# A change to a kernel

A Trainium2 kernel in raw Bass for eight cores. Each change is traced through the code before it is run; then its result is given, and at the end why.

## The inputs

From the reference program:

~~~python
kernel_name = 'mk_vit_tower_d1_tok_img768_r4_cf57db'
~~~

The reference program's inputs, by name, type and shape, before any split over the cores:

~~~text
x: float32 [32, 96, 96, 3]
L0_tok_W: float32 [768, 192]
L0_tok_b: float32 [192]
L0_tok_emb_table: float32 [38, 192]
L0_attn_w_qkv: float32 [576, 192]
L0_attn_w_proj: float32 [192, 192]
L0_attn_b_proj: float32 [192]
L0_ffn_ln1_g: float32 [192]
L0_ffn_ln1_b: float32 [192]
L0_ffn_in_proj_w: float32 [576, 192]
L0_ffn_in_proj_b: float32 [576]
L0_ffn_out_proj_w: float32 [192, 192]
L0_ffn_out_proj_b: float32 [192]
L0_ffn_ln2_g: float32 [192]
L0_ffn_ln2_b: float32 [192]
L0_ffn_router_w: float32 [8, 192]
L0_ffn_router_b: float32 [8]
L0_ffn_w1: float32 [8, 192, 768]
L0_ffn_b1: float32 [8, 768]
L0_ffn_w2: float32 [8, 768, 192]
L0_ffn_b2: float32 [8, 192]
~~~

## The kernel

This version passes the check below. Parts that the changes do not touch are left out, as marked.

~~~python
from contextlib import ExitStack
import numpy as np
import concourse.bass as bass
from concourse import mybir
F32 = mybir.dt.float32
ALU = mybir.AluOpType
ACT = mybir.ActivationFunctionType
AX = mybir.AxisListType
CORES, IMAGES, GRID, PATCH, D = 8, 32, 6, 16, 192
OWN = IMAGES // CORES
OTHERS = IMAGES - OWN
NPATCH = GRID * GRID
TOK = NPATCH + 1
S = TOK + 1
PADS = 64 - TOK
PD = PATCH * PATCH * 3
PC = PD // 128
PIECES = 3
KB = D // 2
OT = 2
PER = OWN // OT
OR = PER * S
XT = 8
XR = OTHERS * NPATCH // XT
TILES = OT + XT
TILE_ROWS = [OR] * OT + [XR] * XT
OWN_COLS = OWN * S
TR = PER * TOK
MC = OWN * TOK
COLS = OWN_COLS + OTHERS * NPATCH
H, DH = 12, 16
HU = 3
NU = H // HU
NG = NU // 2
R = HU * S
UW = 64
UNITS = IMAGES * NU
ITERS = 6
NP = H // 2
HG = H // 4
HP = 128
ALPHA = float(min(np.roots([1.0, 7.0, 15.0, 13.0]).real))
BETA = 7.0 + ALPHA
SHIFT = 13.0 / ALPHA / BETA
STEP = 0.25 * ALPHA * BETA
GROUPS = 4
E, DFF = 8, 768
FC = DFF // 128
EU = E * FC
RING = 12
H_BANKS = 6
FIRST_BLOCK = 8
BLOCKS = [range(0, FIRST_BLOCK)] + [range(j, min(j + H_BANKS, EU)) for j in range(FIRST_BLOCK, EU, H_BANKS)]
KC = D // 64
OUT_ROWS = [slice(0, 32), slice(32, TOK)]
def hidden_bank(j):
    return j % 4 if j < FIRST_BLOCK else (j - FIRST_BLOCK) % H_BANKS
SPREAD = 3
WARM_UP = 7
PE_LEAD = 109
FILL = {(0, 3): 3, (1, 3): 2, (0, 9): 7, (1, 9): 2, (0, 10): 2, (1, 12): 3}
GELU_FILL = 6
LATE = [(0, 11), (1, 11), (1, 12)]
EPS = 1e-5
SCALE = DH ** -0.5
ROOT = float(np.float32(np.sqrt(PADS)))
BIG = 3.0e38
CHUNK_TILES = 2
CHUNK_IMAGES = CHUNK_TILES * XR // NPATCH
CHUNKS = [(0, OWN, 0, OT)] + [(OWN + i * CHUNK_IMAGES, CHUNK_IMAGES, OT + i * CHUNK_TILES, CHUNK_TILES)
                              for i in range(XT // CHUNK_TILES)]
HALVES = 2
KEY_IMAGES = OWN + 2 * CHUNK_IMAGES
def key_image(img):
    return img if img < OWN else OWN + (img - OWN) % (2 * CHUNK_IMAGES)
HALF_ROWS = [slice(0, 64), slice(64, 128)]
BATCHES = [(0, OWN, g, 0) for g in range(NG)]
for chunk in range(1, len(CHUNKS)):
    first = CHUNKS[chunk][0]
    for i, n in ((0, OWN), (OWN, CHUNK_IMAGES - OWN)):
        BATCHES += [(first + i, n, g, chunk) for g in range(NG)]
def last_batch(chunk):
    return max(b for b, batch in enumerate(BATCHES) if batch[3] == chunk)
BATCH_UNITS = [n * HALVES for _, n, _, _ in BATCHES]
UNIT0 = [sum(BATCH_UNITS[:b]) for b in range(len(BATCHES))]
OWN_UNITS = OWN * NU
PAIRS = len(BATCHES) // NG
SUM_ROWS = 64 + HU * PAIRS
SUM_COLS = max(BATCH_UNITS) * S
C_ID = 0
C_SHIFT = C_ID + 128
C_W = C_SHIFT + S
C_HEAD = C_W + 1
C_ONE = C_HEAD + HU
C_HALF = C_ONE + 128
C_STACK = C_HALF + 1
C_SEL = C_STACK + 64
C_COLS = C_SEL + 64 + HU * (PAIRS - 1)
def build(nc, pat_own, pat_oth, w_tok, pos, b_tok, consts, wqk1, wv1, wproj1, bproj1, wqk2, bq2, bk2, wv2, bv2,
          wproj2, bproj2, affine, affine2, router, b_router, w1, w2, b1, b2, pick, out):
    with ExitStack() as ctx:
        embedding = ExitStack()
        scoring = ExitStack()
        def sb(name, shape, stack=ctx):
            return stack.enter_context(nc.sbuf_tensor(f"{name}_sb", shape, F32))
        def sem(name):
            return ctx.enter_context(nc.semaphore(name))
        def sems(name, n):
            return [sem(f"{name}{i}") for i in range(n)]
# ... lines 110 to 116 left out
        X = [sb(f"x_{s}", [128, NP, S]) for s in range(OWN)]
        V = [sb(f"v_{s}", [128, NP, S]) for s in range(OWN)]
        W = [sb(f"w_{s}", [128, NP, S]) for s in range(OWN)]
        gall = [sb(f"gall_{s}", [128, NP, S]) for s in range(OWN)]
        at = sb("at", [64 + S, OWN, H, S])
        ht = sb("ht", [128, RING, MC])
# ... lines 123 to 206 left out
        vs = sb("vs", [64 + S, OT, D])
        ubd = sb("ubd", [128, OWN, NP, 2 * DH])
        red = sb("red", [R, 2])
        diag, fin = sb("diag", [R, 2, R]), sb("fin", [128, 3])
        cinv = sb("cinv", [128, 1])
        idle = sb("idle", [128, 256])
        warm = sb("warm", [1, 1])
        ps = ctx.enter_context(nc.psum_tensor("ps", [128, 8, 512], F32))
# ... lines 215 to 217 left out
        u_bank = [sc_bank[0], sc_bank[1], qk_bank[0], cs_bank]
        inv_bank = [bank[0], bank[1], bank[4], qk_bank[1]]
        spread_max = bank[4][:, 256:512]
        chain_bank = [bank[0:4], bank[4:8]]
        def at2_bank(t, s):
            return chain_bank[t][(0, 3)[s % PER]]
        pair_bank = [ps[:, 2:4, :], ps[:, 6:8, :]]
        spread_bank = [bank[2], bank[5], bank[6]]
        h_bank, y_bank, out_bank = [bank[i] for i in (0, 1, 3, 4, 2, 5)], bank[7], [bank[4], bank[0]]
        tok_in, consts_in, pos_in = sems("tok_in", PIECES), sem("consts_in"), sems("pos_in", 2)
        patches_in = sems("patches_in", OT + XT)
        qk1_in, attn1_in, attn2_in, moe_in, w1_in, w2_in = (sem("qk1_in"), sem("attn1_in"), sem("attn2_in"), sem("moe_in"),
                                                           sem("w1_in"), sem("w2_in"))
        out_done = sem("out_done")
        idle_ready = sem("idle_ready")
        pos_ready, zeroed, zeroed2, cls_done = sems("pos_ready", 2), sem("zeroed"), sem("zeroed2"), sem("cls_done")
        dve_step = sem("dve_step")
        var2_done, veps2_done, rstd2_done = sems("var2_done", OT), sems("veps2_done", OT), sems("rstd2_done", OT)
        vepsu_done, rstdu_done = sems("vepsu_done", OT), sems("rstdu_done", OT)
        var_done, veps_done, rstd_done = sem("var_done"), sem("veps_done"), sem("rstd_done")
        emb_ps, h_done, xn_done, xt_ps, xt_sb = sem("emb_ps"), sem("h_done"), sem("xn_done"), sem("xt_ps"), sem("xt_sb")
        qk_ps, qk_sb = sem("qk_ps"), sem("qk_sb")
        sc_ps, sub_done, exp_done, rz_done, en_done, cs_ps = (sem("sc_ps"), sem("sub_done"), sem("exp_done"), sem("rz_done"),
                                                              sem("en_done"), sem("cs_ps"))
        an_done, at_ps, at_sb, gram_ps, gram_sb = sem("an_done"), sem("at_ps"), sem("at_sb"), sem("gram_ps"), sem("gram_sb")
        v_ps, v_sb, u_ps, u_sb = sem("v_ps"), sem("v_sb"), sem("u_ps"), sem("u_sb")
        diag_done, spread_ps, cinv_done = sem("diag_done"), sem("spread_ps"), sem("cinv_done")
        x_done, x_seen, half_ps, r_done, vw_done = (sems("x_done", OWN), sems("x_seen", OWN), sems("half_ps", OWN),
                                                    sems("r_done", OWN), sems("vw_done", OWN))
        zeroed3 = sem("zeroed3")
        bias_ps, bias_sb = sem("bias_ps"), sem("bias_sb")
        nt_ps, nt_sb, proj_ps = sem("nt_ps"), sem("nt_sb"), sem("proj_ps")
        hown_b, h2_done, u_done, ub_done, xn2_done = sem("hown_b"), sem("h2_done"), sem("u_done"), sem("ub_done"), sem("xn2_done")
        x2_ps, x2_sb, qk2_ps, qk2_sb0, qk2_sb1 = sem("x2_ps"), sem("x2_sb"), sem("qk2_ps"), sem("qk2_sb0"), sem("qk2_sb1")
        v2_ps, v2_sb = sems("v2_ps", OT), sem("v2_sb")
        sc2_ps, sub2_done, exp2_done, an2_done = sem("sc2_ps"), sem("sub2_done"), sem("exp2_done"), sem("an2_done")
        at2_ps, at2_sb, ot_ps, ot_sb, mix_ps = (sem("at2_ps"), sems("at2_sb", PER), sem("ot_ps"),
                                                          sem("ot_sb"), sem("mix_ps"))
        xp_done, xm_n, xm_ps, xm_sb, router_ps, lsh_done, pe8_done = (sem("xp_done"), sem("xm_n"), sem("xm_ps"), sem("xm_sb"),
                                                                      sem("router_ps"), sem("lsh_done"), sem("pe8_done"))
        cmb_done, cmbt_ps, cmbt_sb, cb_ps, cb_sb0, cb_sb1 = (sem("cmb_done"), sem("cmbt_ps"), sem("cmbt_sb"), sem("cb_ps"),
                                                             sem("cb_sb0"), sem("cb_sb1"))
        h_ps, gelu_done, hc_done, down_done, yt_sb, yo_ps, outs_done = (
            sem("h_ps"), sem("gelu_done"), sem("hc_done"), sem("down_done"), sems("yt_sb", OT), sem("yo_ps"),
            sem("outs_done"))
        hacc_done = sem("hacc_done")
        cmbt_zero, warm_done, v2_end, yt_zero = sem("cmbt_zero"), sem("warm_done"), sem("v2_end"), sem("yt_zero")
        block = ctx.enter_context(nc.Block())
        GROUP_PIECES = HALVES + HU
        QK_PIECES = NG * GROUP_PIECES
        class Steps:
            def __init__(self, eng, sem_):
                self.eng, self.sem, self.n = eng, sem_, 0
            def done(self, ins):
                self.n += 1
                ins.then_inc(self.sem, 1)
            def wait(self):
                self.eng.wait_ge(self.sem, self.n)
        def tokens(ap):
            return ap.rearrange("p (s n) -> p s n", n=S)[:, :, 0:TOK]
        def token_cols(t):
            return slice(t * TR, (t + 1) * TR)
        def cols(i):
            return slice(i * OR, (i + 1) * OR) if i < OT else slice(OWN_COLS + (i - OT) * XR, OWN_COLS + (i - OT + 1) * XR)
        def wide(ap, n):
            return ap.unsqueeze(2).to_broadcast([ap.shape[0], ap.shape[1], n])
        def pairs(b):
            return b[0:HP, 0:NP * S].rearrange("p (a n) -> p a n", n=S)
        def images_of(t):
            return range(t * PER, (t + 1) * PER)
        def unit_view(b, n, w=S):
            return b[0:R, 0:n * w].rearrange("p (a n) -> p a n", n=w)
        PE_ORDER = ("E0 E1 E2 T0 W4 E3 T1 Q0 T2 E4 T3 S0 Q1 E5 S1 T4 E6 S2 T5 M0 Q2 M1 E7 S3 T6 E8 S4 T7 M2 "
                    "Q3 M3 E9 S5 T8 S6 T9 M4 Q4 C0 B14 C1 C2 A0 B15 B16 B17 A1 M5 V0 V1 G0 G1 M6 G2 M7 M8 G3").split()
        DVE_ORDER = ("F0 F1 B0 F2 B1 F3 B2 B3 F4 S0 S1 B4 N0 N1 F5 S2 S3 B5 N2 N3 F6 S4 S5 B6 N4 N5 F7 S6 S7 B7 N6 N7 F8 S8 S9 "
                     "B8 N8 N9 F9 S10 S11 B9 N10 S12 S13 N11 A0 N12 N13 S14 S15 S16 S17 N14 N15 N16 N17").split()
        ACT_ORDER = ("T0 T1 Q0 T2 T3 X0 X1 Q1 T4 X2 X3 T5 X4 X5 Q2 T6 X6 X7 T7 X8 X9 Q3 T8 X10 X11 T9 X12 X13 Q4 X14 A0 "
                     "X15 A1 X16 X17 V0 G0 G1 G2 G3").split()
        POOL_ORDER = "R2 R3 R4 C0 N0 N1 R5 N2 N3 R6 N4 N5 R7 N6 N7 R8 N8 N9 R9 N10 N11 N12 N13 H0 H1 N14 N15 N16 N17".split()
        SEQUENCE = [("I", t, k) for k in range(2 * ITERS) for t in range(OT)]
        SEQUENCE += [("C", 0, 0), ("C", 0, 1), ("C", 1, 0), ("C", 1, 1)]
        for k in range(2, 11):
            SEQUENCE += [("C", 0, k), ("C", 1, k)]
        def spread_copy(copy, i):
            n = min(SPREAD, E - i * SPREAD)
            return copy(cb[:, i * SPREAD:i * SPREAD + n, :],
                        spread_bank[i][:, 0:n * MC].rearrange("p (e n) -> p e n", e=n))
        def out_features(copy, t):
            return copy(yt[:, :, t * OR:(t + 1) * OR].rearrange("p c (s n) -> p c s n", n=S)[:, :, :, 0:TOK],
                        y_bank[:, 0:KC * MC].rearrange("p (c s n) -> p c s n", c=KC, n=TOK)[:, :, t * PER:(t + 1) * PER, :])
        def run_sequence(inverse, chain):
            for kind, t, k in SEQUENCE:
                if kind == "I":
                    inverse(t, k)
                else:
                    chain(t, k)
        def run_experts(units, down, chain):
            for n, block_units in enumerate(BLOCKS):
                units(block_units)
                if n == 0:
                    for t, k in LATE:
                        chain(t, k)
                elif down:
                    down(BLOCKS[n - 1])
            if down:
                down(BLOCKS[-1])
        def run(order, steps):
            for step in order:
                steps[step[0]](int(step[1:]))
        @block.sync
        def _(sp):
# ... lines 329 to 357 left out
            for e in range(E):
                sp.dma_start(w1t[:, e, :, :, :], w1[e]).then_inc(w1_in, 16)
            sp.wait_ge(cs_ps, len(BATCHES))
            for e in range(E):
                if e == 0:
                    for s in range(OWN):
                        sp.wait_ge(half_ps[s], 2 * ITERS)
                elif e % 2 == 0:
                    sp.wait_ge((h2_done, x2_ps, sc2_ps)[e // 2 - 1], OT)
                sp.dma_start(w2t[:, e, :], w2[e]).then_inc(w2_in, 16)
            for t in range(OT):
                sp.wait_ge(outs_done, t + 1)
                for rows in OUT_ROWS:
                    sp.dma_start(out[t * PER, rows, :], outs[rows, t, :]).then_inc(out_done, 16)
            sp.wait_ge(out_done, 16 * OWN * len(OUT_ROWS))
        QK1_IN, ATTN1_IN, ATTN2_IN, MOE_IN = 16 * 2, 16 * 4, 16 * 10, 16 * 6
        @block.tensor
        def _(pe):
            mm = nc.tensor.matmul
            def tr(dst, src, n):
                return nc.tensor.transpose(dst, src, ident[0:n, 0:n])
            def keep_busy(free_bank, n):
                for _ in range(n):
                    mm(free_bank[:, 0:128], idle[:, 0:128], idle[:, 0:128], start=True, stop=True)
            def fill(free_bank, n):
                for _ in range(n):
                    mm(free_bank[:, 0:256], idle[:, 0:128], idle[:, 0:256], start=True, stop=True)
            def clear(b):
                mm(b[:, 0:NP * S], idle[:, 0:128], idle[:, 0:NP * S], start=True, stop=True)
            for _ in range(PE_LEAD):
                pe.nop(nofuse=True)
            pe.wait_ge(idle_ready, 1)
            for b in at_bank:
                fill(b[:, NP * S:], 1)
            def embed(i):
                if i > 0:
                    pe.wait_ge(patches_in[i], 16)
                if i >= 2:
                    pe.wait_ge(h_done, i - 1)
                m = TILE_ROWS[i]
                for k in range(PC):
                    if i == 0 and k % (PC // PIECES) == 0:
                        pe.wait_ge(tok_in[k // (PC // PIECES)], 32)
                    src = pt_own[:, i, k, :] if i < OT else pt_oth[:, i - OT, k, :]
                    last = mm(emb_bank[i % 2][0:m, 0:D], src, wtok[:, k, :], start=(k == 0), stop=(k == PC - 1))
                last.then_inc(emb_ps, 1)
            def turn(i):
                if i == 0:
                    pe.wait_ge(consts_in, 16)
                pe.wait_ge(xn_done, i + 1)
                if i >= 1:
                    pe.wait_ge(xt_sb, i)
                m = TILE_ROWS[i]
                tr(tr_bank[0:KB, 0:m], xn[0:m, i % 2, 0:KB], m)
                tr(tr_bank[0:KB, 128:128 + m], xn[0:m, i % 2, KB:D], m).then_inc(xt_ps, 1)
            def qk(chunk):
                first, n, t0, nt_ = CHUNKS[chunk]
                cs = slice(cols(t0).start, cols(t0 + nt_ - 1).stop)
                width = cs.stop - cs.start
                if chunk == 0:
                    pe.wait_ge(qk1_in, QK1_IN)
                pe.wait_ge(xt_sb, t0 + nt_)
                for g in range(NG):
                    if chunk >= 1:
                        pe.wait_ge(qk_sb, (chunk - 1) * QK_PIECES + (g + 1) * GROUP_PIECES)
                    for kind in range(2):
                        dst = qk_bank[g][:, kind * width:(kind + 1) * width]
                        mm(dst, wqk[0][0][:, 2 * g + kind, :], xt[:, 0, cs], start=True, stop=False)
                        last = mm(dst, wqk[0][1][:, 2 * g + kind, :], xt[:, 1, cs], start=False, stop=True)
                    last.then_inc(qk_ps, 1)
            def batch_scores(b):
                g = b % NG
                img, n, _, chunk = BATCHES[b]
                pe.wait_ge(qk_sb, QK_PIECES * chunk + GROUP_PIECES * (g + 1))
                if b == 2:
                    pe.wait_ge(cls_done, 2 * NG)
                if b >= 2:
                    pe.wait_ge(sub_done, b - 1)
                for i in range(n):
                    c = i * HALVES * S
                    last = mm(sc_bank[g][0:R, c:c + HALVES * S], qm[:, g, img + i, :, :].rearrange("p h n -> p (h n)"),
                              kt[:, g, key_image(img + i), :, :].rearrange("p k n -> p (k n)"), start=True, stop=True)
                last.then_inc(sc_ps, 1)
            def scores(pair):
                for g in range(NG):
                    batch_scores(NG * pair + g)
            def sums(pair):
                pe.wait_ge(en_done, NG * (pair + 1))
                for g, rows in enumerate(HALF_ROWS):
                    b = NG * pair + g
                    n = BATCH_UNITS[b]
                    mm(cs_bank[rows, 0:n * S], sel[pair], ex[:, UNIT0[b]:UNIT0[b] + n, :].rearrange("p u n -> p (u n)"),
                       start=(pair == 0), stop=(pair == PAIRS - 1)).then_inc(cs_ps, 1)
            def clear_inverse(s):
                if s == 0:
                    pe.wait_ge(h_done, TILES)
                if s == 2:
                    pe.wait_ge(xt_sb, TILES)
                if s == 3:
                    pe.wait_ge(qk_sb, QK_PIECES * len(CHUNKS))
                clear(inv_bank[s])
            def own_rows(s):
                return slice(s % PER * 64, s % PER * 64 + S)
            def own_at(pair):
                pe.wait_ge(an_done, 2)
                for t in range(NU):
                    for s in range(pair * PER, (pair + 1) * PER):
                        last = mm(at_bank[pair][own_rows(s), t * R:(t + 1) * R], an[:, s, t, :], ident[0:R, 0:R],
                                  start=True, stop=True)
                last.then_inc(at_ps, 1)
            def own_v(pair):
                if pair == 0:
                    pe.wait_ge(attn1_in, ATTN1_IN)
                    pe.wait_ge(qk_sb, QK_PIECES * (len(CHUNKS) - 1) + GROUP_PIECES)
                for k in range(2):
                    for s in range(pair * PER, (pair + 1) * PER):
                        last = mm(qk_bank[0][own_rows(s), pair * D:(pair + 1) * D], xt[:, k, s * S:(s + 1) * S], wv[0][k][:, :],
                                  start=(k == 0), stop=(k == 1))
                last.then_inc(v_ps, 1)
            def own_gram(s):
                pe.wait_ge(at_sb, 1 if s == 0 else OT)
                if s >= 2:
                    pe.wait_ge(gram_sb, s - 1)
                for h in range(H):
                    p, rows = h // 2, slice(h % 2 * 64, h % 2 * 64 + S)
                    last = mm(emb_bank[s % 2][rows, p * S:(p + 1) * S], at[own_rows(s), s // PER, h, :],
                              at[own_rows(s), s // PER, h, :], start=True, stop=True)
                last.then_inc(gram_ps, 1)
            def own_u(s):
                if s < 2:
                    pe.wait_ge(sub_done, len(BATCHES) - 1 + s)
                if s == 0:
                    pe.wait_ge(v_sb, 1)
                for h in range(H):
                    p, rows = h // 2, slice(h % 2 * 64, h % 2 * 64 + S)
                    last = mm(u_bank[s][rows, p * DH:(p + 1) * DH], at[own_rows(s), s // PER, h, :], vs[own_rows(s), s // PER, h * DH:(h + 1) * DH],
                              start=True, stop=True)
                last.then_inc(u_ps, 1)
            run(PE_ORDER, {"W": lambda n: fill(cs_bank, n), "E": embed, "T": turn, "Q": qk, "S": scores, "M": sums, "A": own_at, "G": own_gram, "V": own_v,
                           "C": clear_inverse, "B": batch_scores})
            pe.wait_ge(sub_done, len(BATCHES))
            fill(sc_bank[1], 1)
            pe.wait_ge(diag_done, 2)
            mm(spread_max[:, 0:2 * R], ones[0:R, :], diag[:, :, :].rearrange("p a n -> p (a n)"), start=True, stop=True)\
                .then_inc(spread_ps, 1)
            for s in range(PER):
                own_u(s)
            clear_inverse(OWN - 1)
            def taken(sem_, n):
                pe.wait_ge(sem_, n)
                pe.sem_inc(sem_, -n)
            def products(s, left, right, seen=None):
                for h in range(H):
                    p, half, rows = h // 2, HALF_ROWS[h % 2], slice(h % 2 * 64, h % 2 * 64 + S)
                    last = mm(inv_bank[s][rows, p * S:(p + 1) * S], left[half, p, :], right[half, p, :], start=True, stop=True)
                    if h == 0 and seen:
                        last.then_inc(seen, 1)
                last.then_inc(half_ps[s], 1)
            def square(s):
                taken(x_done[s], 1)
                products(s, X[s], X[s], x_seen[s])
            def multiply(s):
                taken(vw_done[s], 2)
                products(s, V[s], W[s])
            def project(src, l, t, dst):
                n = (NG, HG)[l]
                for g in range(n):
                    last = mm(dst, src[:, t, g, :], wproj[l][:, g, :], start=(g == 0), stop=(g == n - 1))
                return last
            def features(t, dst):
                tr(dst[0:KB, 0:OR], xn2[:, t, 0:KB], OR)
                return tr(dst[0:KB, OR:2 * OR], xn2[:, t, KB:D], OR)
            def values2(t, i):
                tok = slice((t * PER + i) * S, (t * PER + i + 1) * S)
                dst = chain_bank[t][1][0:S, i * D:(i + 1) * D]
                mm(dst, x2[0][:, tok], wv[1][0][:, :], start=True, stop=False)
                mm(dst, x2[1][:, tok], wv[1][1][:, :], start=False, stop=True).then_inc(v2_ps[t], 1)
            def chain(t, k):
                C = chain_bank[t]
                tok = slice(t * OR, (t + 1) * OR)
                images = range(t * PER, (t + 1) * PER)
                if k == 0:
# ... lines 540 to 542 left out
                    for s in images:
                        for p in range(NP):
                            g, j = p // 3, p % 3
                            c = g * OR + s % PER * S
                            last = mm(C[0][j * 32:(j + 1) * 32, c:c + S], ubd[0:64 + S, s, p, :], X[s][0:64 + S, p, :], start=True, stop=True)
                    last.then_inc(nt_ps, 1)
                    if t == 0:
# ... lines 550 to 554 left out
                if k == 1 and t == 1:
                    pe.wait_ge(attn2_in, ATTN2_IN)
                    for g in range(HG):
                        last = mm(C[2][0:OR, 0:D], bv[:, g, :], wproj[1][:, g, :], start=(g == 0), stop=(g == HG - 1))
                    last.then_inc(bias_ps, 1)
                if k == 3:
                    pe.wait_ge(xn2_done, t + 1)
                    features(t, C[0]).then_inc(x2_ps, 1)
                if k == 4:
# ... lines 564 to 566 left out
                    for g in range(NG):
                        if t == 1 and g == 0:
                            pe.wait_ge(bias_sb, 1)
                        for kind in range(2):
                            dst = C[2 + g][:, kind * OR:(kind + 1) * OR]
                            mm(dst, wqk[1][0][:, 2 * g + kind, :], x2[0][:, tok], start=True, stop=False)
                            last = mm(dst, wqk[1][1][:, 2 * g + kind, :], x2[1][:, tok], start=False, stop=True)
                        last.then_inc(qk2_ps, 1)
                if k == 5:
                    for g, ready in enumerate((qk2_sb0, qk2_sb1)):
# ... lines 577 to 579 left out
                        for s in images:
                            c = s % PER * HALVES * S
                            last = mm(C[2 + g][0:R, c:c + HALVES * S], qm2[:, g, s, :, :].rearrange("p h n -> p (h n)"),
                                      kt2[:, g, s, :, :].rearrange("p k n -> p (k n)"), start=True, stop=True)
                    last.then_inc(sc2_ps, 1)
                    if t == OT - 1:
# ... lines 586 to 593 left out
                if k == 7:
# ... lines 595 to 599 left out
                    for s in images:
                        for h in range(H):
                            c = h // 4 * OR + s % PER * S
                            last = mm(C[2][h % 4 * 32:(h % 4 + 1) * 32, c:c + S], v2[0:TOK, s, h * DH:h * DH + 32], at[0:TOK, s, h, :],
                                      start=True, stop=True)
                    last.then_inc(ot_ps, 1)
                if k == 8:
# ... lines 607 to 613 left out
                if k == 10:
# ... lines 615 to 617 left out
                    for c in range(KC):
                        last = mm(C[2][0:TR, 0:E], xm[0:64, c, token_cols(t)], wr[:, c, :], start=(c == 0), stop=(c == KC - 1))
                    last.then_inc(router_ps, 1)
                if k == 11:
                    pe.wait_ge(cmb_done, t + 1)
                    tr(C[2][0:E, 0:TR], cmb[0:TR, t, :], TR).then_inc(cmbt_ps, 1)
                if k == 12:
                    pe.wait_ge(cmbt_sb, OT)
                    for e in range(E):
                        i = e % SPREAD * MC
                        last = mm(spread_bank[e // SPREAD][:, i:i + MC], pickt[:, e, :], cmbt[:, :], start=True, stop=True)
                        if e % SPREAD == SPREAD - 1 or e == E - 1:
                            last.then_inc(cb_ps, 1)
            def hidden(units):
                for j in range(units.start, units.stop, 2):
# ... lines 633 to 640 left out
                    elif j >= 4:
                        pe.wait_ge(gelu_done, j + 2 - (4 if j < FIRST_BLOCK + 4 else H_BANKS))
                    for c in range(KC):
                        for i, rows in enumerate(HALF_ROWS):
                            last = mm(h_bank[hidden_bank(j + i)][:, 0:MC], w1t[rows, e, f // 2, c, :], xm[rows, c, :],
                                      start=(c == 0), stop=(c == KC - 1))
                            if c == KC - 1:
                                last.then_inc(h_ps, 1)
            def down(units):
                if units.start == 0:
                    pe.wait_ge(w2_in, 16 * E)
                    for c in range(KC):
                        mm(y_bank[0:64, c * MC:(c + 1) * MC], b2t[:, c * 64:(c + 1) * 64], cmbt[:, :],
                           start=(c == 0), stop=False)
                for j in range(units.start, units.stop, 2):
                    pe.wait_ge(hc_done, j + 2)
                    for c in range(KC):
                        for i, rows in enumerate(HALF_ROWS):
                            e, f = (j + i) // FC, (j + i) % FC
                            last = mm(y_bank[rows, c * MC:(c + 1) * MC], w2t[:, e, f * D + c * 64:f * D + (c + 1) * 64],
                                      ht[:, (j + i) % RING, :], start=(j == 0 and i == 1 and c == 0), stop=(j + 2 == EU and c == KC - 1))
                            if c == KC - 1:
# ... lines 663 to 668 left out
            def busy_chain(t, k):
                keep_busy(y_bank if k > 9 else bank[3], FILL.get((t, k), 0))
                chain(t, k)
            run_sequence(lambda t, k: None, busy_chain)
            run_experts(hidden, down, busy_chain)
            for t in range(OT):
                pe.wait_ge(yt_sb[t], 1)
                tok = slice(t * OR, (t + 1) * OR)
                for c in range(KC):
                    last = mm(out_bank[t][0:OR, c * 64:(c + 1) * 64], yt[:, c, tok], stack, start=True, stop=True)
                last.then_inc(yo_ps, 1)
        @block.scalar
        def _(act):
            def copy(dst, src, scale=1.0):
                return nc.scalar.activation(dst, src, ACT.Copy, scale=scale)
            def turned(i):
                act.wait_ge(xt_ps, i + 1)
                m = TILE_ROWS[i]
                copy(xt[:, :, cols(i)], tr_bank[0:KB, 0:256].rearrange("p (k n) -> p k n", k=2)[:, :, 0:m]).then_inc(xt_sb, 1)
            def qk(chunk):
                first, n, _, _ = CHUNKS[chunk]
                toks = (0, S) if chunk == 0 else (1, TOK)
                width = n * (toks[1] - toks[0])
                if chunk == 0:
# ... lines 693 to 696 left out
                for g in range(NG):
                    act.wait_ge(qk_ps, chunk * NG + g + 1)
                    keys, queries = [qk_bank[g][:, i * width:(i + 1) * width].rearrange("p (b n) -> p b n", b=n) for i in range(2)]
                    for half, rows in enumerate(HALF_ROWS):
                        place = key_image(first)
                        copy(kt[rows, g, place:place + n, half, toks[0]:toks[1]], keys[rows]).then_inc(qk_sb, 1)
                    for h in range(HU):
                        copy(qm[:, g, first:first + n, h, toks[0]:toks[1]], queries, head[h]).then_inc(qk_sb, 1)
            def exp(b):
                act.wait_ge(sub_done, b + 1)
                part = ex[:, UNIT0[b]:UNIT0[b] + BATCH_UNITS[b], :]
                nc.scalar.activation(part, part, ACT.Exp, scale=SCALE).then_inc(exp_done, 1)
            def own_at(pair):
                act.wait_ge(at_ps, pair + 1)
                copy(at[0:64 + S, pair, :, :], at_bank[pair][0:64 + S, 0:H * S].rearrange("p (h n) -> p h n", n=S)).then_inc(at_sb, 1)
            def own_v(_):
                act.wait_ge(v_ps, OT)
                copy(vs[:, :, :], qk_bank[0][0:64 + S, 0:OT * D].rearrange("p (s n) -> p s n", s=OT)).then_inc(v_sb, 1)
            def own_g(s):
                act.wait_ge(gram_ps, s + 1)
                copy(gall[s][0:HP, :, :], pairs(emb_bank[s % 2])).then_inc(gram_sb, 1)
            def own_u(s):
                if s == 0:
                    act.wait_ge(zeroed3, 1)
                act.wait_ge(u_ps, s + 1)
                for h in range(2):
                    rows = slice(h * 64, h * 64 + S)
                    copy(ubd[rows, s, :, h * DH:(h + 1) * DH],
                         u_bank[s][rows, 0:NP * DH].rearrange("p (a n) -> p a n", n=DH)).then_inc(u_sb, 1)
            run(ACT_ORDER, {"T": turned, "Q": qk, "X": exp, "A": own_at, "V": own_v, "G": own_g})
            def inverse(t, k):
                if t == k == 0:
                    act.wait_ge(cinv_done, 1)
                    act.wait_ge(gram_sb, OWN)
                    for s in (1, 3):
                        copy(X[s][0:HP, :, :], gall[s][0:HP, :, :], cinv[0:HP, :]).then_inc(x_done[s], 1)
                    for s in range(PER):
                        own_u(s)
                if k % 2 == 1:
                    for s in images_of(t):
                        act.wait_ge(half_ps[s], k + 1)
                        copy(X[s][0:HP, :, :], pairs(inv_bank[s]), STEP).then_inc(x_done[s], 1)
            def affine_out(dst, src, c, done):
                nc.scalar.activation(dst, src, ACT.Identity, bias=aff[:, c + 1:c + 2], scale=aff[:, c:c + 1]).then_inc(done, 1)
            def chain(t, k):
                C = chain_bank[t]
                tok = slice(t * OR, (t + 1) * OR)
                images = slice(t * PER, (t + 1) * PER)
                if k == 0:
                    act.wait_ge(nt_ps, t + 1)
                    copy(nt[:, t, :, :], C[0][0:KB, 0:NG * OR].rearrange("p (g n) -> p g n", g=NG)).then_inc(nt_sb, 1)
                    if t == 0:
                        own_u(PER)
# ... lines 750 to 769 left out
                if k == 6:
                    if t == 0:
                        for i in range(OT):
                            act.wait_ge(v2_ps[i], PER)
                            copy(v2[:, i * PER:(i + 1) * PER, 0:D],
                                 chain_bank[i][1][0:S, 0:PER * D].rearrange("p (s n) -> p s n", s=PER)).then_inc(v2_sb, 1)
                    act.wait_ge(at2_ps, PER * t + 1)
                    copy(at[0:TOK, t * PER, :, :], at2_bank(t, 0)[0:TOK, 0:H * S].rearrange("p (h n) -> p h n", n=S))\
                        .then_inc(at2_sb[0], 1)
                if k == 7:
                    act.wait_ge(ot_ps, t + 1)
                    copy(ot[:, t, :, :], C[2][:, 0:HG * OR].rearrange("p (g n) -> p g n", g=HG)).then_inc(ot_sb, 1)
                if k == 9:
                    act.wait_ge(xm_ps, t + 1)
# ... lines 784 to 792 left out
                if k == 11:
                    act.wait_ge(cmbt_ps, t + 1)
                    if t == 0:
                        act.wait_ge(cmbt_zero, 1)
                    copy(cmbt[0:E, token_cols(t)], C[2][0:E, 0:TR]).then_inc(cmbt_sb, 1)
                if k == 12:
                    for i in range(0, -(-E // SPREAD), 2):
                        act.wait_ge(cb_ps, i + 1)
                        spread_copy(copy, i).then_inc(cb_sb0, 1)
            def gelu(units):
                for j in units:
                    e, f = j // FC, j % FC
                    act.wait_ge(h_ps, j + 1)
                    if j >= RING:
                        act.wait_ge(down_done, j - RING + 1)
                    nc.scalar.activation(ht[:, j % RING, :], h_bank[hidden_bank(j)][:, 0:MC], ACT.Gelu, bias=b1t[:, e, f:f + 1])\
                        .then_inc(gelu_done, 1)
            run_sequence(inverse, chain)
            nc.scalar.activation(warm[:, :], idle[0:1, 0:1], ACT.Gelu).then_inc(warm_done, 1)
            act.wait_ge(warm_done, 1)
            run_experts(gelu, None, chain)
            act.wait_ge(down_done, EU)
            act.wait_ge(yt_zero, 1)
            for t in range(OT):
                out_features(copy, t).then_inc(yt_sb[t], 1)
            for t in range(OT):
                act.wait_ge(outs_done, t + 1)
# ... lines 820 to 822 left out
        def _(dve):
            VE = nc.vector
            st = Steps(dve, dve_step)
            def front(i):
                m = TILE_ROWS[i]
                pattern = 0 if i < OT else 1 + (i - OT) % 2
                h = hown[:, i, :] if i < OT else hx[:, i % 2, :]
                dve.wait_ge(emb_ps, i + 1)
                if i in (0, OT):
                    dve.wait_ge(pos_ready[i // OT], 1)
                if i >= OT + 2:
                    dve.wait_ge(xn_done, i - 1)
                VE.tensor_tensor(h, emb_bank[i % 2][0:m, 0:D], posb[0:m, pattern, :], ALU.add).then_inc(h_done, 1)
                dve.wait_ge(h_done, i + 1)
                st.done(VE.bn_stats(stats[0:m, i % 2, :], h))
                st.wait()
                VE.bn_aggr(mv[0:m, i % 2, :], stats[0:m, i % 2, :]).then_inc(var_done, 1)
            def back(i):
                m, p = TILE_ROWS[i], i % 2
                h = hown[:, i, :] if i < OT else hx[:, p, :]
                dve.wait_ge(rstd_done, i + 1)
                if i >= 2:
                    dve.wait_ge(xt_ps, i - 1)
                VE.tensor_scalar(xn[0:m, p, :], h, mv[0:m, p, 0:1], rstd[0:m, p:p + 1], ALU.subtract, ALU.mult).then_inc(xn_done, 1)
            def shift(b):
                n, u0 = BATCH_UNITS[b], UNIT0[b]
                src = unit_view(sc_bank[b % 2], n)
                dve.wait_ge(sc_ps, b + 1)
                st.done(VE.tensor_reduce(mx[:, u0:u0 + n], src, axis=AX.X, op=ALU.max))
                st.wait()
                VE.tensor_tensor(ex[:, u0:u0 + n, :], src, wide(mx[:, u0:u0 + n], S), ALU.subtract).then_inc(sub_done, 1)
            def norm(b):
                n, u0 = BATCH_UNITS[b], UNIT0[b]
                us = slice(u0, u0 + n)
                dve.wait_ge(exp_done, b + 1)
                st.done(VE.tensor_reduce(zs[:, us], ex[:, us, :], axis=AX.X, op=ALU.add))
                st.wait()
                st.done(VE.scalar_tensor_tensor(zr[:, us], ex[:, us, S - 1], float(PADS - 1), zs[:, us], ALU.mult, ALU.add))
                st.wait()
                VE.reciprocal(rz[:, us], zr[:, us]).then_inc(rz_done, 1)
                dve.wait_ge(rz_done, b + 1)
                st.done(VE.tensor_tensor(rowsum[:, us], zr[:, us], rz[:, us], ALU.mult))
            def own_a(_):
                dve.wait_ge(consts_in, 16)
                for g in range(NG):
                    dve.wait_ge(en_done, g + 1)
                    units = ex[:, UNIT0[g]:UNIT0[g] + BATCH_UNITS[g], :].rearrange("p (s k) n -> p s k n", k=HALVES)
                    st.done(VE.tensor_scalar(an[:, :, g * HALVES:(g + 1) * HALVES, :], units, wcol, None, ALU.mult))
                st.wait()
                for g in range(NG):
                    pad = an[:, :, g * HALVES:(g + 1) * HALVES, S - 1]
                    VE.tensor_scalar(pad, pad, ROOT, None, ALU.mult).then_inc(an_done, 1)
            def own_u(s):
                dve.wait_ge(zeroed3, 1)
                dve.wait_ge(u_ps, s + 1)
                for h in range(2):
                    rows = slice(h * 64, h * 64 + S)
                    VE.tensor_copy(ubd[rows, s, :, h * DH:(h + 1) * DH],
                                   u_bank[s][rows, 0:NP * DH].rearrange("p (a n) -> p a n", n=DH)).then_inc(u_sb, 1)
            VE.memset(idle[:, :], 0.0).then_inc(idle_ready, 1)
            st.done(VE.memset(red[:, :], 0.0))
            run(DVE_ORDER, {"F": front, "B": back, "S": shift, "N": norm, "A": own_a})
            st.wait()
            st.done(VE.tensor_reduce(red[:, 0:1], rowsum[:, :], axis=AX.X, op=ALU.max))
            st.wait()
            VE.tensor_scalar(diag[:, 0, :], ident[0:R, 0:R], red[:, 0:1], None, ALU.mult).then_inc(diag_done, 1)
            dve.wait_ge(cs_ps, len(BATCHES))
            st.done(VE.tensor_reduce(red[0:SUM_ROWS, 1:2], cs_bank[0:SUM_ROWS, 0:SUM_COLS], axis=AX.X, op=ALU.max))
            st.wait()
# ... lines 892 to 901 left out
            def inverse(t, k):
                n = k // 2
                if t == k == 0:
                    dve.wait_ge(gram_sb, OWN)
                    for s in (0, 2):
                        VE.tensor_scalar(X[s][0:HP, :, :], gall[s][0:HP, :, :], cinv[0:HP, :], None, ALU.mult).then_inc(x_done[s], 1)
                if k % 2 == 0:
                    for s in images_of(t):
                        dve.wait_ge(half_ps[s], k + 1)
                        VE.scalar_tensor_tensor(W[s][0:HP, :, :], pairs(inv_bank[s]), 1.0 / ALPHA, X[s][0:HP, :, :],
                                                ALU.mult, ALU.add).then_inc(vw_done[s], 1)
                        dve.wait_ge(r_done[s], n + 1)
                        VE.scalar_tensor_tensor(V[s][0:HP, :, :], pairs(inv_bank[s]), -1.0 / BETA, V[s][0:HP, :, :],
                                                ALU.mult, ALU.add).then_inc(vw_done[s], 1)
            def moments(t, src, after_, count):
                dve.wait_ge(after_, count)
                st.done(VE.bn_stats(stat2[:, t, :], src))
                st.wait()
                VE.bn_aggr(mv2[:, t, :], stat2[:, t, :]).then_inc(var2_done[t], 1)
            def normalize(t, dst, src, rs, rs_done, nth, done):
                dve.wait_ge(rs_done, nth)
                VE.tensor_scalar(dst, src, mv2[:, t, 0:1], rs[:, t:t + 1], ALU.subtract, ALU.mult).then_inc(done, 1)
            def chain(t, k):
                C = chain_bank[t]
# ... lines 926 to 1010 left out
            def weigh(units):
                if units.start == 0:
                    dve.wait_ge(cb_sb0, 2)
                    dve.wait_ge(cb_sb1, 1)
                for j in units:
                    dve.wait_ge(gelu_done, j + 1)
                    VE.tensor_tensor(ht[:, j % RING, :], ht[:, j % RING, :], cb[:, j // FC, :], ALU.mult).then_inc(hc_done, 1)
# ... lines 1018 to 1026 left out
        def _(pool):
            G = nc.gpsimd
            def inv_sqrt(dst, ve, var, nth, var_done, veps_done, rstd_done, factor=None, eps=EPS):
                pool.wait_ge(var_done, nth)
                if factor:
                    G.tensor_scalar(ve, var, factor, eps, ALU.mult, ALU.add).then_inc(veps_done, 1)
                else:
                    G.tensor_scalar(ve, var, eps, None, ALU.add).then_inc(veps_done, 1)
                pool.wait_ge(veps_done, nth)
                G.tensor_tensor(dst, ve, minus_half[0:dst.shape[0], :], ALU.pow).then_inc(rstd_done, 1)
            def tile(i):
                m, p = TILE_ROWS[i], i % 2
                inv_sqrt(rstd[0:m, p:p + 1], veps[0:m, p:p + 1], mv[0:m, p, 1:2], i + 1, var_done, veps_done, rstd_done)
            def softmax(b):
                us = slice(UNIT0[b], UNIT0[b] + BATCH_UNITS[b])
                pool.wait_ge(rz_done, b + 1)
                G.tensor_tensor(ex[:, us, :], ex[:, us, :], wide(rz[:, us], S), ALU.mult).then_inc(en_done, 1)
            def class_token(_):
                pool.wait_ge(qk_sb, QK_PIECES)
                for g in range(NG):
                    G.tensor_copy(qm[:, g, OWN:, :, 0], qm[:, g, 0, :, 0].unsqueeze(1).to_broadcast([128, OTHERS, HU]))\
                        .then_inc(cls_done, 1)
                    G.tensor_copy(kt[:, g, OWN:, :, 0], kt[:, g, 0, :, 0].unsqueeze(1).to_broadcast([128, KEY_IMAGES - OWN, HALVES])).then_inc(cls_done, 1)
# ... lines 1050 to 1061 left out
            def residual(t):
                if t == 0:
                    pool.wait_ge(attn1_in, ATTN1_IN)
                pool.wait_ge(xn_done, t + 1)
                G.tensor_tensor(hown[:, t, :], hown[:, t, :], bproj[0][:, :], ALU.add).then_inc(hown_b, 1)
            run(POOL_ORDER, {"R": tile, "C": class_token, "N": softmax, "H": residual})
            def inverse(t, k):
                if k % 2 == 0:
                    for s in images_of(t):
                        pool.wait_ge(x_seen[s], k // 2 + 1)
                        G.tensor_tensor(V[s][0:HP, :, :], X[s][0:HP, :, :], shift_eye.unsqueeze(1).to_broadcast([HP, NP, S]), ALU.add)\
                            .then_inc(r_done[s], 1)
            def chain(t, k):
# ... lines 1075 to 1093 left out
def core_images(c):
    return [(c * OWN + i) % IMAGES for i in range(IMAGES)]
def kernel(**inputs):
# ... lines 1097 to 1101 left out
    def by_feature(rows):
        return rows.reshape(rows.shape[0], PC, 128).transpose(2, 1, 0)
# ... lines 1104 to 1116 left out
    consts[:, C_STACK:C_STACK + 64] = np.tile(np.eye(64, dtype=f), (2, 1))
# ... lines 1118 to 1128 left out
    UF = HU * DH
    def qk_columns(w):
        o = np.zeros((w.shape[1], 2 * NG, 128), f)
        for g in range(NG):
            for kind in range(2):
                for half in range(2):
                    r0 = (1 - kind) * D + (2 * g + half) * UF
                    o[:, 2 * g + kind, half * 64:half * 64 + UF] = w[r0:r0 + UF].T
        return o
    def qk_layout(w):
        return qk_columns(w)
    def v_dense(w):
        return w[2 * D:].T
    def proj_dense(w):
        return w.T.reshape(NG, KB, D).transpose(1, 0, 2)
    def by_head(rows):
        o = np.zeros((4, 32, HG, rows.shape[1]), f)
        o[:, 0:DH] = rows.reshape(HG, 4, DH, rows.shape[1]).transpose(1, 2, 0, 3)
        return o.reshape(128, HG, rows.shape[1])
# ... lines 1148 to 1157 left out
    for n, name in enumerate(("g", "b")):
# ... lines 1159 to 1161 left out
        for c in range(KC):
            affine2[:, 2 * c + n] = np.tile(v2[c * 64:(c + 1) * 64], 2)
# ... lines 1164 to 1166 left out
    shared = {
        "w_tok": a["L0_tok_W"].reshape(PC, 128, D).transpose(1, 0, 2), "pos": pos, "b_tok": b_tok, "consts": consts,
        "wqk1": qk_layout(wq), "wv1": v_dense(wq), "wproj1": proj_dense(a["L0_attn_w_proj"]),
        "bproj1": np.tile(a["L0_attn_b_proj"], (OR, 1)),
        "wqk2": qk_layout(wi), "bq2": bq2, "bk2": bk2, "wv2": v_dense(wi),
        "bv2": by_head(np.tile(bi[2 * D:, None], (1, OR))),
        "wproj2": by_head(a["L0_ffn_out_proj_w"].T), "bproj2": np.tile(a["L0_ffn_out_proj_b"], (OR, 1)), "affine": affine,
        "affine2": affine2, "router": a["L0_ffn_router_w"].T.reshape(KC, 64, E).transpose(1, 0, 2), "b_router": np.tile(a["L0_ffn_router_b"], (OR, 1)),
# ... lines 1175 to 1189 left out
    aps = {k: nc.dram_tensor(k, v.shape, F32, kind="ExternalInput").ap() for k, v in in_maps[0].items()}
    out = nc.dram_tensor("out", (OWN, TOK, D), F32, kind="ExternalOutput").ap()
# ... lines 1192 to 1195 left out
~~~

## The check

Each version is built for the chip and then run in the instruction-level simulator with its race detector on. The run must end, and the outputs must be finite and agree with the reference within bounds. A version can fail by a data race, a semaphore race, a deadlock, NaN or inf, wrong values, a read of memory that it has not written, or a refusal by the build. The simulator fills memory that was never written with NaN and refuses most reads of bytes that still belong to an earlier tile. The race detector takes semaphore waits and drains, with what follows from them, as order. Queue order serves between TensorE's matmuls and transposes, except in the row-tile case below; on another engine it does not order a compute instruction's write after an earlier compute instruction's read, whatever the distance. It also counts as data races, when nothing orders them, two engines on one PSUM bank and 32-partition quadrant, reads included; two matmuls from different row tiles of one tiling mode into one bank and quadrant; and two Pool instructions in which different Q7 cores both read or both write the same 16 partitions, the cores being counted from each operand's start partition. A wait on an engine's compute instruction covers its earlier compute instructions. Most reads of SBUF or PSUM bytes last written under another tensor's name are refused, padding included.

## Change 1, to the kernel above

~~~diff
--- before.py
+++ after.py
@@ -57,7 +57,7 @@
     return j % 4 if j < FIRST_BLOCK else (j - FIRST_BLOCK) % H_BANKS
 SPREAD = 3
 WARM_UP = 7
-PE_LEAD = 109
+PE_LEAD = 125
 FILL = {(0, 3): 3, (1, 3): 2, (0, 9): 7, (1, 9): 2, (0, 10): 2, (1, 12): 3}
 GELU_FILL = 6
 LATE = [(0, 11), (1, 11), (1, 12)]
@@ -240,6 +240,7 @@
         sc_ps, sub_done, exp_done, rz_done, en_done, cs_ps = (sem("sc_ps"), sem("sub_done"), sem("exp_done"), sem("rz_done"),
                                                               sem("en_done"), sem("cs_ps"))
         an_done, at_ps, at_sb, gram_ps, gram_sb = sem("an_done"), sem("at_ps"), sem("at_sb"), sem("gram_ps"), sem("gram_sb")
+        cleared = sem("cleared")
         v_ps, v_sb, u_ps, u_sb = sem("v_ps"), sem("v_sb"), sem("u_ps"), sem("u_sb")
         diag_done, spread_ps, cinv_done = sem("diag_done"), sem("spread_ps"), sem("cinv_done")
         x_done, x_seen, half_ps, r_done, vw_done = (sems("x_done", OWN), sems("x_seen", OWN), sems("half_ps", OWN),
@@ -288,11 +289,11 @@
         def unit_view(b, n, w=S):
             return b[0:R, 0:n * w].rearrange("p (a n) -> p a n", n=w)
         PE_ORDER = ("E0 E1 E2 T0 W4 E3 T1 Q0 T2 E4 T3 S0 Q1 E5 S1 T4 E6 S2 T5 M0 Q2 M1 E7 S3 T6 E8 S4 T7 M2 "
-                    "Q3 M3 E9 S5 T8 S6 T9 M4 Q4 C0 B14 C1 C2 A0 B15 B16 B17 A1 M5 V0 V1 G0 G1 M6 G2 M7 M8 G3").split()
+                    "Q3 M3 E9 S5 T8 S6 T9 M4 Q4 M5 B14 V0 B15 B16 A0 B17 A1 M6 V1 G0 G1 G2 M7 M8 G3").split()
         DVE_ORDER = ("F0 F1 B0 F2 B1 F3 B2 B3 F4 S0 S1 B4 N0 N1 F5 S2 S3 B5 N2 N3 F6 S4 S5 B6 N4 N5 F7 S6 S7 B7 N6 N7 F8 S8 S9 "
                      "B8 N8 N9 F9 S10 S11 B9 N10 S12 S13 N11 A0 N12 N13 S14 S15 S16 S17 N14 N15 N16 N17").split()
-        ACT_ORDER = ("T0 T1 Q0 T2 T3 X0 X1 Q1 T4 X2 X3 T5 X4 X5 Q2 T6 X6 X7 T7 X8 X9 Q3 T8 X10 X11 T9 X12 X13 Q4 X14 A0 "
-                     "X15 A1 X16 X17 V0 G0 G1 G2 G3").split()
+        ACT_ORDER = ("T0 T1 Q0 T2 T3 X0 X1 Q1 T4 X2 X3 T5 X4 X5 Q2 T6 X6 X7 T7 X8 X9 Q3 T8 X10 X11 T9 Z0 Z1 Z2 X12 X13 Q4 Z3 X14 "
+                     "X15 A0 X16 X17 A1 V0 G0 G1 G2 G3").split()
         POOL_ORDER = "R2 R3 R4 C0 N0 N1 R5 N2 N3 R6 N4 N5 R7 N6 N7 R8 N8 N9 R9 N10 N11 N12 N13 H0 H1 N14 N15 N16 N17".split()
         SEQUENCE = [("I", t, k) for k in range(2 * ITERS) for t in range(OT)]
         SEQUENCE += [("C", 0, 0), ("C", 0, 1), ("C", 1, 0), ("C", 1, 1)]
@@ -382,8 +383,6 @@
             def fill(free_bank, n):
                 for _ in range(n):
                     mm(free_bank[:, 0:256], idle[:, 0:128], idle[:, 0:256], start=True, stop=True)
-            def clear(b):
-                mm(b[:, 0:NP * S], idle[:, 0:128], idle[:, 0:NP * S], start=True, stop=True)
             for _ in range(PE_LEAD):
                 pe.nop(nofuse=True)
             pe.wait_ge(idle_ready, 1)
@@ -448,18 +447,12 @@
                     n = BATCH_UNITS[b]
                     mm(cs_bank[rows, 0:n * S], sel[pair], ex[:, UNIT0[b]:UNIT0[b] + n, :].rearrange("p u n -> p (u n)"),
                        start=(pair == 0), stop=(pair == PAIRS - 1)).then_inc(cs_ps, 1)
-            def clear_inverse(s):
-                if s == 0:
-                    pe.wait_ge(h_done, TILES)
-                if s == 2:
-                    pe.wait_ge(xt_sb, TILES)
-                if s == 3:
-                    pe.wait_ge(qk_sb, QK_PIECES * len(CHUNKS))
-                clear(inv_bank[s])
             def own_rows(s):
                 return slice(s % PER * 64, s % PER * 64 + S)
             def own_at(pair):
                 pe.wait_ge(an_done, 2)
+                if pair == 0:
+                    pe.wait_ge(cleared, OWN - 1)
                 for t in range(NU):
                     for s in range(pair * PER, (pair + 1) * PER):
                         last = mm(at_bank[pair][own_rows(s), t * R:(t + 1) * R], an[:, s, t, :], ident[0:R, 0:R],
@@ -494,7 +487,7 @@
                               start=True, stop=True)
                 last.then_inc(u_ps, 1)
             run(PE_ORDER, {"W": lambda n: fill(cs_bank, n), "E": embed, "T": turn, "Q": qk, "S": scores, "M": sums, "A": own_at, "G": own_gram, "V": own_v,
-                           "C": clear_inverse, "B": batch_scores})
+                           "B": batch_scores})
             pe.wait_ge(sub_done, len(BATCHES))
             fill(sc_bank[1], 1)
             pe.wait_ge(diag_done, 2)
@@ -502,7 +495,7 @@
                 .then_inc(spread_ps, 1)
             for s in range(PER):
                 own_u(s)
-            clear_inverse(OWN - 1)
+            pe.wait_ge(cleared, OWN)
             def taken(sem_, n):
                 pe.wait_ge(sem_, n)
                 pe.sem_inc(sem_, -n)
@@ -723,7 +716,13 @@
                     rows = slice(h * 64, h * 64 + S)
                     copy(ubd[rows, s, :, h * DH:(h + 1) * DH],
                          u_bank[s][rows, 0:NP * DH].rearrange("p (a n) -> p a n", n=DH)).then_inc(u_sb, 1)
-            run(ACT_ORDER, {"T": turned, "Q": qk, "X": exp, "A": own_at, "V": own_v, "G": own_g})
+            def clear(s):
+                if s < 2:
+                    act.wait_ge(h_done, TILES)
+                else:
+                    act.wait_ge(*((xt_sb, TILES) if s == 2 else (qk_sb, QK_PIECES * len(CHUNKS))))
+                copy(inv_bank[s][:, 0:NP * S], idle[:, 0:NP * S]).then_inc(cleared, 1)
+            run(ACT_ORDER, {"Z": clear, "T": turned, "Q": qk, "X": exp, "A": own_at, "V": own_v, "G": own_g})
             def inverse(t, k):
                 if t == k == 0:
                     act.wait_ge(cinv_done, 1)
~~~

### Trace

1. The hunks, in order.
 - `PE_LEAD` goes from 109 to 125: start-up nops on TensorE.
 - A new semaphore `cleared`.
 - `PE_ORDER` loses C0, C1 and C2, moves M5 ahead of B14, V0 ahead of B15, and A0, A1, M6 and V1 around.
 - `ACT_ORDER` gains Z0 to Z3, and its A0 and A1 come later.
 - The TensorE helper `clear` goes.
 - `clear_inverse` goes with its waits on `h_done`, `xt_sb` and `qk_sb`; `own_at(0)` gains `wait_ge(cleared, 3)`.
 - The dictionary entry "C" goes from the TensorE run.
 - `clear_inverse(OWN - 1)` becomes `wait_ge(cleared, 4)`.
 - ScalarE gains `clear(s)`, which writes columns 0:228 of `inv_bank[s]` from `idle`.

2. `PE_LEAD`: the nops precede `pe.wait_ge(idle_ready, 1)` and carry no semaphore. Only start time shifts.

3. Legality of the new operand. `copy(inv_bank[s][:, 0:NP * S], idle[:, 0:NP * S])` reads fp32 SBUF, 128 x 228, and writes fp32 PSUM. `idle` is 256 wide and NP * S = 6 * 38 = 228, inside 512. The Trainium skill on PSUM allows ScalarE to write 4-byte dtypes. Is `idle` written and ordered for ScalarE? `VE.memset(idle...)` is the first VectorE instruction, and Z0 waits `h_done` 10 from later VectorE instructions, which covers it.

4. Do the written-bits matter now that ScalarE clears? By the Trainium skill's PSUM page, ScalarE writes neither set nor clear them. The later matmuls on these banks are `own_at`, `own_gram`, `products` and the spread matmul, all with `start=True`, so each overwrites. Rows 38 to 63 and 102 to 127 need only data that is zero. The copies supply it.

5. Z0 and Z1, banks 0 and 1. The definitions of `emb_bank`, `at_bank`, `tr_bank`, `sc_bank`, `qk_bank` and `cs_bank` are left out; the old waits imply that banks 0 and 1 are the embedding banks, bank 4 the transpose bank. Could a matmul or a VectorE read still be in those banks? `front(9)` makes the tenth increment with `.then_inc(h_done, 1)` on its `tensor_tensor` and had waited `emb_ps` 10. After `h_done` reaches 10, E0 to E9 and all F reads are complete. The start-up fills into `at_bank` columns 228:484 precede E0 on TensorE and are covered too. The next matmuls there are A1 and G0, behind A0, which now waits `cleared` 3. No open overlap.

6. Z2, bank 4. It waits `xt_sb` 10, the increment of T9's copy, which had waited `xt_ps` 10. All transposes and their reads are done. The next use is A0, issued after its own wait on 3. The increments come from one engine in order Z0, Z1, Z2, Z3, so 3 includes Z2.

7. Z3, `qk_bank[1]`. It waits `qk_sb` QK_PIECES * 5 = 50, with QK_PIECES = 2 * 5 = 10, so every copy of chunk 4 has read the bank and Q4's matmuls are complete. Does TensorE touch `qk_bank[1]` between Q4 and the inverse? `own_v` uses `qk_bank[0]`, `own_u(2)` uses `qk_bank[0]`, `own_u(3)` uses `cs_bank`. `products(3)` comes after `pe.wait_ge(cleared, OWN)`.

8. Readers of the cleared rows. `copy(at[0:64 + S, ...], at_bank[pair][0:64 + S, ...])` reads rows 38:64: columns 0:228 from Z2 or Z1, columns 228:456 from the start-up fill, part of it since overwritten by the transposes. Order is Z to `cleared` 3 to A0 to `at_ps`. VectorE's `pairs(inv_bank[s])` reads 128 rows after `half_ps[s]`, raised by matmuls behind `cleared` 4. `own_g` reads banks 0 and 1 after `gram_ps`, also behind A0. All follow through waits.

9. Waits removed from TensorE. `h_done` 10 is implied by T9's `xn_done` 10. `xt_sb` 10 is in Q4 (`t0 + nt_` = 10). `qk_sb` 50 is in B15 (10 * 4 + 5 * 2). Nothing that relied on them loses its order.

10. Can the new orders deadlock? There are 18 batches, and 14 to 17 belong to chunk 4.
 - M5 now waits `en_done` 12 before B14. Pool N11 needs VectorE N11, which sits after S12 and S13; these need `sc_ps` 14 from S6, already issued. N11 also needs X11, ahead of T9 on ScalarE. Pool R9 needs F9, done. It proceeds.
 - ScalarE after T9: Z0 (F9 done), Z1, Z2 (own T9), X12 (S12), X13 (S13), Q4 (`qk_ps` 10 from TensorE Q4, ahead of M5), Z3.
 - B14 needs `qk_sb` 45 and `sub_done` 13. V0 needs `qk_sb` 45. B15 needs 50 and `sub_done` 14. B16 needs `sub_done` 15: VectorE N12, N13, then S14, fed by X12, X13 and B14.
 - A0 needs `an_done` 2 (VectorE A0, before N12) and `cleared` 3. B17 needs `sub_done` 16, from S15 after B15.
 - M6 needs `en_done` 14, Pool N13, ahead of H0.
 - ScalarE X14, X15, A0: `sub_done` 16 and `at_ps` 1. X16 and X17 need B16 and B17, both before G0. A1, then V0 with `v_ps` 2, then G0.
 - TensorE G1 needs `at_sb` 2; G2 needs `gram_sb` 1, from ScalarE G0; V1 is ahead of G0. M7 and M8 need N15 and N17. G3 needs `gram_sb` 2.
 No cycle in the printed lines.

11. V0 is earlier: is `qk_bank[0]` free? `qk_sb` 45 is the fifth piece of chunk 4's group 0, so that bank has been read. V0 writes columns 0:192, V1 columns 192:384 with `start=True`; V1 clears bits only, and V0's sum is already complete. `own_v` on ScalarE waits for both. `attn1_in` is also waited for by Pool H0, ahead of N14; the sync block's issue lines are left out, so a wait there cannot be tested.

12. M5 is earlier: M0 to M8 stay ascending in `cs_bank`, `start` only at pair 0 and `stop` at pair 8. V0 and A0 go to other banks. A raised `cs_ps` count reaches only the printed waits for 18. Is any step lost or doubled? B14 to B17, A0, A1, V0, V1, G0 to G3 and M0 to M8 each appear once, and no "C" step stays in `PE_ORDER`.

13. `gram` against `at_bank`: G0 waits `at_sb` 1, G1 waits 2. ScalarE's A0 and A1 moved later, but the counts keep their meaning. `vs` is still written after X17 and after `v_ps` 2, which now also covers M6, so nothing in its memory frees later than before.

14. `cleared` has one incrementing engine and TensorE as sole waiter, and is never decremented; a wait for 3 needs the first three increments, since ScalarE completes in queue order. No semaphore race.

15. Weighing: no fault was found in the printed lines. The riskiest new access is Z0's ScalarE write into bank 0 while TensorE still runs; `act.wait_ge(h_done, TILES)` closes it behind, and `pe.wait_ge(cleared, OWN - 1)` ahead. The remaining doubt is the unprinted bank table and sync waits. The forecast is a pass.

Verdict before the run: it passes the check (chance of passing: 90 in 100).

### Result

The version passed the check. It also gave the right result on a Trainium2 chip.

## Why change 1 passed

A near version failed with a data race:

~~~text
RaceCondition: Single-core race (core 0)
WRITE(ps) without proper synchronization with prior op READ(ps) which is Activation instruction #62, but this WRITE is only synchronized with Activation instructions through #59.
Prior Instruction I-1486 : ACT Activation wait:S[xt_ps]>=10 out=[dt.float32@xt_sb_set+1034:[[2320, 96], [1160, 2], [1, 126]]] in=[dt.float32@ps_set+2048:[[4096, 96], [128, 2], [1, 126]], 0, 1, 0] func=ActivationFunctionType.Copy  update:S[xt_sb]++1
Current Instruction I-1491 : ACT Activation out=[dt.float32@ps_set+133120:[[4096, 32], [1, 228]]] in=[dt.float32@idle_sb_set+8192:[[256, 32], [1, 228]], 0, 1, 0] func=ActivationFunctionType.Copy  update:S[cleared]++1
~~~

From that version to this one:

~~~diff
--- before.py
+++ after.py
@@ -720,5 +720,7 @@
                 if s < 2:
                     act.wait_ge(h_done, TILES)
-                copy(inv_bank[s][32:64, 0:NP * S], idle[32:64, 0:NP * S]).then_inc(cleared, 1)
+                else:
+                    act.wait_ge(*((xt_sb, TILES) if s == 2 else (qk_sb, QK_PIECES * len(CHUNKS))))
+                copy(inv_bank[s][:, 0:NP * S], idle[:, 0:NP * S]).then_inc(cleared, 1)
             run(ACT_ORDER, {"Z": clear, "T": turned, "Q": qk, "X": exp, "A": own_at, "V": own_v, "G": own_g})
             def inverse(t, k):
~~~

The place where it could most easily have broken is Z2 on ScalarE. Step T9 copies the transpose bank into `xt`, and shortly after it on the same engine Z2 overwrites that bank. By the check's rule, queue order outside TensorE does not order a compute instruction's write after an earlier compute instruction's read; a wait or a drain must. Here the wait is `(xt_sb, TILES)`: T9's copy makes the tenth increment, so the write starts after that read has completed.

The near version ran without it. Its message names the pair: I-1486 waits `xt_ps` >= 10, reads at ps+2048 and increments `xt_sb`; I-1491 writes at ps+133120 and increments `cleared`. With 8 * 512 = 4096 elements per partition, 133120 is partition 32, element 2048, and 2048 / 512 is bank 4 for both. The synchronization reached Activation #59, not #62. In that version only `s < 2` waited, and the copies covered rows 32:64.

Z3 has the same shape: Q4's copies read `qk_bank[1]`, and `(qk_sb, QK_PIECES * len(CHUNKS))`, 50, covers them. Without it a race is likely, but not run on its own. Z0 and Z1 follow VectorE's reads through `h_done` 10. Towards TensorE, `wait_ge(cleared, OWN - 1)` and `wait_ge(cleared, OWN)` order the later matmuls.

The trace in hindsight. Step 6 decided it: it ties Z2 to T9's increment, the wait whose absence the near run reports; step 7 does the same for Z3. Step 4 is false in "The later matmuls on these banks are `own_at`, `own_gram`, `products` and the spread matmul, all with `start=True`": `values2` later writes `chain_bank[0][1]`, which is bank 1, with a second matmul at `start=False`. Its group opens with `start=True`, so the conclusion stands. The weighing ranks Z0 as riskiest, while the near run failed at Z2. Step 5 inferred the bank table from the old waits, since its definitions are left out; the message confirms bank 4 for the transposes. The pass settles the left-out sync waits of step 11 for the simulator, and the chip run gave the right result.

To carry over. When a PSUM clear moves from TensorE to ScalarE, check that a wait that covers ScalarE's own last read of the bytes it overwrites, or an explicit drain, comes before the clear, since the detector does not take its queue order as ordering a compute instruction's write after an earlier compute instruction's read.
